# A change to a kernel

A Trainium2 kernel in raw Bass. Each change is traced through the code before it is run; then its result is given, and at the end why.

## The inputs

The reference program's inputs, by name, type and shape:

~~~text
L0_attn_x: float32 [1, 4096, 256]
L0_attn_ln_gamma: float32 [256]
L0_attn_ln_beta: float32 [256]
L0_attn_W_up: float32 [256, 256]
L0_attn_b_up: float32 [256]
L0_attn_conv_w: float32 [128, 1, 3]
L0_attn_conv_b: float32 [128]
L0_attn_W_delta: float32 [128, 128]
L0_attn_b_delta: float32 [128]
L0_attn_W_B: float32 [128, 64]
L0_attn_W_C: float32 [128, 64]
L0_attn_A_log: float32 [128, 64]
L0_attn_D: float32 [128]
L0_attn_W_down: float32 [128, 256]
L0_attn_b_down: float32 [256]
L0_ffn_gate: float32 [256, 8]
L0_ffn_experts_w1: float32 [8, 256, 1024]
L0_ffn_experts_w2: float32 [8, 1024, 256]
L0_ffn_experts_w3: float32 [8, 256, 1024]
~~~

## The kernel

This version passes the check below. Parts that the changes do not touch are left out, as marked.

~~~python
from contextlib import ExitStack
import numpy as np
import concourse.bass as bass
from concourse import mybir
P = 128
T, D, E, I, N = 4096, 256, 8, 1024, 64
NT = T // P
CH = 512
NC = T // CH
TC = CH // P
PAIRS = P // 2
QUADS = PAIRS // 4
PAIR_COUNT = NC * PAIRS
SLOT = P
FULL = 2 * T // SLOT
TILES = FULL + E - 1
KS = I // P
STEPS = KS // 2
SW = 2 * SLOT
WROW = 2 * 2 * P + D
BLOCKS = 2 * NT
BATCH = 4
BATCHES = BLOCKS // BATCH
TR = 4
H_RING, P_RING, B_RING, D_RING = 8, 8, 2, 4
EARLY_SETS, SETS = 3, 7
YH_RING = 6
EPS = 1e-5
# ... lines 29 to 35 stand in the diff
LOAD_OF = dict(step=4, out=2, rows=1, down=2, delta=2, b=2, c=2)
WORK_AFTER = dict(conv=("pairs", 10), add=("pairs", 12), tanh=("pairs", 15), sigmoid=("pairs", 17), silu=("pairs", 19),
                  right=("pairs", 20),
                  exp=("delta", 2), ln=("delta", 3),
# ... lines 40 to 81 left out
        for name, (kind, after) in WORK_AFTER.items():
# ... lines 83 to 87 left out
def mamba_and_experts(nc, x, gam, bet, w_up, b_up, conv_w, conv_b, w_dl, b_dl, w_b2, w_c2, a_log,
                      dvec, w_dn, b_dn, gate, w_all, c_ident, c_upper, c_pick, c_win, c_first,
                      c_start, c_token, out):
    with ExitStack() as ctx:
        def sb(name, shape, dt=F32):
            return ctx.enter_context(nc.sbuf_tensor(name, shape, dt))
        def sem(name):
            return ctx.enter_context(nc.semaphore(name))
        xn_d = nc.dram_tensor("xn_d", [T, D], F32).ap()
        results = nc.dram_tensor("results", [2 * T + TILES * P, D], F32).ap()
        delta_d = nc.dram_tensor("delta_d", [P, T], F32).ap()
        parts_d = nc.dram_tensor("parts_d", [2, P, T], F32).ap()
        xn = sb("xn", [P, NT, D])
# ... lines 101 to 110 left out
        a_neg = sb("a_neg", [P, PAIRS])
# ... lines 112 to 116 left out
        iota = sb("iota", [P, P])
        tiles = sb("tiles", [P, TILES])
# ... lines 119 to 142 left out
        ones, first, start, token = (hid[:, 3, a:b] for a, b in ((0, P), (P, P + E), (P + E, P + E + TILES),
# ... lines 144 to 149 left out
        def yh_row(c):
            return (YH_RING - 1 - c % YH_RING) * TC
        prob, slot_hi, slot_lo, goal = (route[:, 2 * k:2 * k + 2, :] for k in range(4))
        ring = arena[:, :].rearrange("p (r t) -> p r t", t=CH)
        colsT = (xgT[:, :, :, :].rearrange("p (x a) h t -> p x (a h t)", x=2), ring[:, 22:24, :])
        h_ring, p_ring = ring[:, 0:H_RING, :], ring[:, H_RING:H_RING + P_RING, :]
        b_ring = ring[:, H_RING + P_RING:H_RING + P_RING + B_RING, :]
# ... lines 157 to 163 stand in the diff
            return (xg, o_sb)[b % 2][:, :, :].rearrange("p s c -> p (s c)").rearrange("p (n c) -> p n c", c=P)
        def hots(b):
            home = ring[:, 8 + 2 * (b % 2):10 + 2 * (b % 2), :].rearrange("p a t -> p (a t)")
            return home[:, 0:BATCH * 2 * TILES].rearrange("p (n a h) -> p n a h", n=BATCH, a=2)
        def blocks(rep, b):
            return rep[:, b // (NT // BATCH), (b * BATCH) % NT:(b * BATCH) % NT + BATCH]
# ... lines 170 to 191 left out
        banks = [ctx.enter_context(nc.psum_tensor(f"bank{i}", [P, 512], F32)) for i in range(8)]
        a_bank, du_bank, y_bank = banks[0:2], banks[2:4], banks[4]
        gu_bank, o_bank = banks[5:7], banks[7]
        def last_bank(c, h):
            return banks[2 * (c % 2) + h]
        def bank_of(turn):
            return gu_bank[NUMBER[turn] % 2]
# ... lines 199 to 208 stand in the diff
        s_equal, s_val, s_hot, s_perm, s_placed = (sem(k) for k in ("s_equal", "s_val", "s_hot", "s_perm", "s_placed"))
        s_gatew, s_tapset = sem("s_gatew"), sem("s_tapset")
        s_cv, s_cvs, s_taps, s_first_sum, s_tanh, s_sig, s_u, s_sr = (sem(k) for k in ("s_cv", "s_cvs", "s_taps", "s_first_sum", "s_tanh", "s_sig", "s_u", "s_sr"))
        s_dp, s_bc, s_bcev, s_sp, s_dlt, s_hi = (sem(k) for k in ("s_dp", "s_bc", "s_bcev", "s_sp", "s_dlt", "s_hi"))
        s_partd = sem("s_partd")
        s_stack = [sem("s_stack0"), sem("s_stack1")]
        s_dl = [sem(f"s_dl{i}") for i in range(D_RING)]
        s_sel, s_exp, s_bm, s_scan = (sem(k) for k in ("s_sel", "s_exp", "s_bm", "s_scan"))
        s_carry, s_hc, s_red, s_gated = (sem(k) for k in ("s_carry", "s_hc", "s_red", "s_gated"))
        s_dn, s_add, s_bias = (sem(k) for k in ("s_dn", "s_add", "s_bias"))
        s_w = [sem(f"s_w{i}") for i in range(KS)]
        s_xg, s_tr = sem("s_xg"), sem("s_tr")
        s_gu, s_xgT, s_th, s_gt, s_ue, s_hid = (sem(k) for k in ("s_gu", "s_xgT", "s_th", "s_gt", "s_ue", "s_hid"))
        s_o, s_oev = sem("s_o"), sem("s_oev")
        s_res = sem("s_res")
        s_ld = [sem(f"s_ld{k}") for k in range(NC)]
        s_again = sem("s_again")
        s_st = [sem(f"s_st{k}") for k in range(4)]
        s_f, s_tf, s_mix, s_fin = (sem(k) for k in ("s_f", "s_tf", "s_mix", "s_fin"))
# ... lines 228 to 230 left out
        def ge(eng, s, n):
            if n > 0:
                eng.wait_ge(s, n)
        block = ctx.enter_context(nc.Block())
        @block.sync
        def _(sp):
            sp.dma_start(ident[:, :], c_ident).then_inc(s_first, 16)
            sp.dma_start(gsb[:, :, :], gate.rearrange("(h p) e -> p h e", p=P)).then_inc(s_first, 16)
            sp.dma_start(token[:, :], c_token).then_inc(s_first, 16)
            sp.dma_start(cpick, c_pick).then_inc(s_first, 16)
# ... lines 241 to 243 left out
            for dst, src in ((upper, c_upper), (win[:, :], c_win.rearrange("(c n) w -> n c w", c=2)),
# ... lines 245 to 247 left out
                             (a_neg[:, :], a_log.rearrange("(c n) k -> n c k", c=2)),
                             (vec[:, 0:2], gam), (vec[:, 2:4], bet), (vec[:, 4:6], b_up),
                             (vec[:, 6:9], conv_w), (vec[:, 9:10], conv_b), (vec[:, 10:11], b_dl),
# ... lines 251 to 257 stand in the diff
                sp.wait_ge(s_dlt, (c + 1) * KD)
                sp.dma_start(delta_d[:, cols(c)], stage("dlt")).then_inc(s_partd, 16)
                for n, name in enumerate(("hi", "lo")):
                    sp.dma_start(parts_d[n, :, cols(c)], stage(name)).then_inc(s_partd, 16)
            def load_stack(c):
                sp.wait_ge(s_partd, STORES * (c + 1))
# ... lines 264 to 268 left out
            def load_weights(i, steps):
# ... lines 270 to 278 left out
                with sp.Else():
                    for k in slots:
                        ge(sp, s_o, STEPS * (i - 1) + k // 2 + 1)
                        sp.sem_inc(s_w[k], 16)
# ... lines 283 to 289 left out
            sp.wait_ge(s_table, 1)
            sp.wait_ge(s_ytr, YH_RING)
            load_weights(0, (0, 1))
            sp.wait_ge(s_ytr, NC)
            load_weights(0, (2, 3))
            for s in range(PAIR_COUNT):
# ... lines 296 to 304 left out
                if s == RESULTS_AT:
                    sp.wait_ge(s_o, STEPS * TILES)
                    sp.wait_ge(s_res, 16 * TILES)
                    for c in range(EARLY_SETS):
                        load_results(c)
                if s == AGAIN_AT:
                    sp.wait_ge(s_bm, (NC - 1) * PAIRS)
                    sp.wait_ge(s_hc, (NC - 1) * PAIRS)
                    sp.wait_ge(s_partd, STORES * NC)
                    sp.wait_ge(s_red, QUADS * (NC - 1) + 1)
                if s >= AGAIN_AT and (s - AGAIN_AT) % 5 == 0 and s < AGAIN_AT + 5 * NC:
                    c = (s - AGAIN_AT) // 5
                    sp.dma_start(x_again[c], x[0, cols(c), :].rearrange("(n p) c -> p n c", p=P)).then_inc(s_again, 16)
            sp.wait_ge(s_gated, NC)
            sp.wait_ge(s_carry, NC * QUADS)
            for c in range(EARLY_SETS, SETS):
                load_results(c)
            for c in range(NC):
                sp.wait_ge(s_fin, 2 * c + 2)
                sp.dma_start(out[0, cols(c), :].rearrange("(n p) c -> p n c", p=P), out_rows(c)).then_inc(s_st[c % 4], 16)
                if c + SETS < NC:
                    load_results(c + SETS)
            for k in range(4):
# ... lines 328 to 340 stand in the diff
                                        bass.IndirectOffsetOnAxis(source[:, i:i + 1], 0)).then_inc(s_xg, 16)
            def state_by_c(s):
                c = s // PAIRS
                if s % PAIRS == 0:
                    pool.wait_ge(s_bcev, 2 * c + 2)
                if s == 0:
                    pool.wait_ge(s_perm, BATCHES)
                pool.wait_ge(s_scan, s + 1)
                ge(pool, s_red, (s - P_RING) // 4 + 1)
                pool.tensor_tensor(p_ring[:, s % P_RING, :], h_ring[:, s % H_RING, :], of_chunk(c_rep, c, 2),
                                   ALU.mult).then_inc(s_hc, 1)
            def bias_rows(c):
                pool.wait_ge(s_xst, 16 * 4)
                rows = xn[:, c * TC:(c + 1) * TC, 0:D]
                pool.tensor_tensor(rows, rows, bdn[:, :].unsqueeze(1).broadcast_to([P, TC, D]), ALU.add).then_inc(s_bias, 1)
            def hidden(i, j):
# ... lines 357 to 360 left out
                pool.tensor_tensor(hid[:, k % 4, :], gt[:, k % 2, :], ue[:, k % 2, :], ALU.mult).then_inc(s_hid, 1)
# ... lines 362 to 381 left out
            def silu_of_left(c):
# ... lines 383 to 385 left out
                pool.tensor_tensor(stage("u"), stage("thl"), stage("cv"), ALU.mult).then_inc(s_u, 1)
            def gate_of_right(c):
                pool.wait_ge(s_sig, 2 * c + 2)
                ge(pool, s_dn, 2 * (c - 1))
                pool.tensor_tensor(sr[:, c % 2, :], stage("thr"), b_rep[:, cols(c)], ALU.mult).then_inc(s_sr, 1)
            def delta_sum(c, part):
                base = KD * c
                if part == 0:
                    pool.wait_ge(s_sp, KS_P * c + 5)
                    pool.tensor_tensor(stage("dlt"), stage("dlt"), stage("ln"), ALU.add).then_inc(s_dlt, 1)
                elif part == 1:
                    pool.wait_ge(s_sp, KS_P * c + 6)
                    pool.tensor_tensor(stage("wm"), stage("wm"), stage("ex"), ALU.subtract).then_inc(s_dlt, 1)
                elif part == 2:
                    pool.wait_ge(s_dlt, base + 2)
                    pool.tensor_tensor(stage("dlt"), stage("dlt"), stage("wm"), ALU.subtract).then_inc(s_dlt, 1)
                else:
                    pool.wait_ge(s_dlt, base + 3)
                    pool.wait_ge(s_u, c + 1)
                    pool.tensor_tensor(stage("du"), stage("dlt"), stage("u"), ALU.mult).then_inc(s_dlt, 1)
            def low_part(c):
                pool.wait_ge(s_hi, c + 1)
# ... lines 408 to 420 stand in the diff
            for s in range(PAIR_COUNT):
                if s:
                    state_by_c(s - 1)
# ... lines 424 to 442 left out
            for c in range(NC):
                pool.wait_ge(s_ld[c], 32)
                pool.tensor_tensor(result_rows(c, 0), result_rows(c, 0), result_rows(c, 1), ALU.add).then_inc(s_f, 1)
        @block.scalar
        def _(act):
            def pick_columns(part):
                chosen = cpick.rearrange("p (a c) -> p a c", c=2).unsqueeze(2).broadcast_to([P, QUADS, N, 2])
                return act.activation(pick[:, part * QUADS:(part + 1) * QUADS, :].rearrange("p a (n c) -> p a n c", c=2),
                                      chosen, ACT.Identity, scale=mask[:, part:part + 1])
# ... lines 452 to 457 stand in the diff
                for h in range(2):
                    ins = act.activation(colsT[c % 2][:, h, :], banks[2 * (c % 2) + h][:, :], ACT.Copy)
                ins.then_inc(s_xev, 1)
            def evict_logits(c):
                act.wait_ge(s_logit, c + 1)
                ge(act, s_lback, c - 1)
                act.activation(logits_T[:, c % 2, :], (y_bank, o_bank)[c % 2][:, 0:P], ACT.Copy).then_inc(s_lcopy, 1)
            def make_taps():
                act.wait_ge(s_setup, 1)
                for tap in range(3):
                    act.activation(taps[:, tap, :], ident[:, :], ACT.Identity, scale=half[:, tap:tap + 1])
                act.activation(taps[:, 3, :], ident[:, :], ACT.Identity, scale=vec[:, 11:12]).then_inc(s_tapset, 1)
            act.wait_ge(s_first, 16 * FIRSTS)
            act.wait_ge(s_mask, 2)
            pick_columns(0)
            pick_columns(1).then_inc(s_pick, 1)
            roots = {0: 0, 1: 1, 3: 2, 5: 3}
# ... lines 475 to 480 stand in the diff
                evict_x(c)
                if c:
                    evict_logits(c - 1)
                if c == 5:
                    make_taps()
            def scale_rows(c):
                ge(act, s_ytr, c - YH_RING + 1)
                for n in range(c * TC, (c + 1) * TC):
                    ins = act.activation(yh[:, yh_row(c) + n % TC, :], xn[:, n, :], ACT.Identity, scale=rs2[:, n:n + 1])
                ins.then_inc(s_yh, 1)
            def evict_columns(c):
                act.wait_ge(s_ytr, c + 1)
                if c < 2:
                    act.wait_ge(s_logit, NC - 1 + c)
                ge(act, s_lr, c - 1)
                for h in range(2):
                    ins = act.activation(colsT[c % 2][:, h, :], banks[h][:, :], ACT.Identity,
                                         bias=vec[:, 2 + h:3 + h], scale=vec[:, h:h + 1])
                ins.then_inc(s_yev, 1)
            def evict_halves(c):
                left, right = half_banks(c)
                act.wait_ge(s_lr, c + 1)
                act.activation(c_rep[:, c, 2:CH + 2], left[:, :], ACT.Identity, bias=vec[:, 4:5])
                if c < NC - 1:
                    act.activation(c_rep[:, c + 1, 0:2], left[:, CH - 2:CH], ACT.Identity, bias=vec[:, 4:5])
                act.activation(b_rep[:, cols(c)], right[:, :], ACT.Identity, bias=half[:, 4:5], scale=0.5).then_inc(s_lrev, 1)
            def evict_conv(c):
                act.wait_ge(s_cv, c + 1)
                act.activation(stage("cv"), product_bank(c, "conv")[:, :], ACT.Identity, bias=half[:, 3:4]).then_inc(s_cvs, 1)
            def tap_product(c, part):
                if part == 0:
                    act.wait_ge(s_partd, STORES * c)
                    act.wait_ge(s_lrev, c + 1)
                tap = 2 - part
                act.activation(stage(("cv", "thl", "thr")[part]), of_chunk(c_rep, c, tap), ACT.Identity,
                               bias=0.0 if part else half[:, 3:4], scale=half[:, tap:tap + 1]).then_inc(s_taps, 1)
# ... lines 517 to 522 left out
            def sigmoids(c, part):
                act.wait_ge(s_tanh, 2 * c + 1 + part)
                name = ("thl", "thr")[part]
                act.activation(stage(name), stage(name), ACT.Identity, bias=1.0).then_inc(s_sig, 1)
            def softplus(c, part):
                if part == 0:
                    act.wait_ge(s_dp, c + 1)
                    act.activation(stage("ex"), product_bank(c, "delta")[:, :], ACT.Abs, bias=vec[:, 10:11]).then_inc(s_sp, 1)
                    act.activation(stage("dlt"), product_bank(c, "delta")[:, :], ACT.Relu, bias=vec[:, 10:11]).then_inc(s_sp, 1)
                elif part == 1:
                    act.wait_ge(s_sp, KS_P * c + 1)
                    act.activation(stage("ex"), stage("ex"), ACT.Exp, scale=-1.0).then_inc(s_sp, 1)
                elif part == 2:
                    act.wait_ge(s_sp, KS_P * c + 3)
                    act.activation(stage("wm"), stage("ex"), ACT.Identity, bias=1.0).then_inc(s_sp, 1)
                    act.activation(stage("ln"), stage("ex"), ACT.Ln, bias=1.0).then_inc(s_sp, 1)
                else:
                    act.wait_ge(s_sp, KS_P * c + 4)
                    act.activation(stage("wm"), stage("wm"), ACT.Identity, bias=-1.0).then_inc(s_sp, 1)
# ... lines 542 to 544 left out
            def evict_b(c):
                act.wait_ge(s_bc, 2 * c + 1)
                act.wait_ge(s_sr, c + 1)
                act.activation(b_rep[:, cols(c)], product_bank(c, "b")[:, :], ACT.Copy).then_inc(s_bcev, 1)
            def evict_c(c):
                act.wait_ge(s_bc, 2 * c + 2)
                act.activation(of_chunk(c_rep, c, 2), product_bank(c, "c")[:, :], ACT.Copy).then_inc(s_bcev, 1)
            def load_delta(s):
                c, ch = s // PAIRS, 32 * (s % 4) + 2 * ((s % PAIRS) // 4)
                if s % PAIRS == 0:
                    act.wait_ge(s_partd, STORES * (c + 1))
# ... lines 556 to 561 stand in the diff
                               ).then_inc(s_xgT, 1)
            def tanh_and_up(i, j):
                k, bank = STEPS * i + j, bank_of(("step", i, j))
                act.wait_ge(s_gu, k + 1)
                ge(act, s_gt, k)
                act.activation(th[:, :], bank[:, 0:SW], ACT.Tanh, scale=0.5).then_inc(s_th, 1)
                ge(act, s_hid, k - 1)
                act.activation(ue[:, k % 2, :], bank[:, SW:2 * SW], ACT.Copy).then_inc(s_ue, 1)
            def evict_out(i):
                act.wait_ge(s_o, STEPS * (i + 1))
                if i == 0:
                    act.wait_ge(s_placed, 5)
                ge(act, s_res, 16 * i)
                act.activation(o_sb[:, i % 2, :], o_bank[:, 0:D], ACT.Identity, scale=weight[:, i:i + 1]).then_inc(s_oev, 1)
            def save_carry(q):
                act.wait_ge(s_scan, 4 * q + 4)
# ... lines 578 to 596 left out
            act.wait_ge(s_stat, 40)
            scale_rows(0)
            evict_logits(NC - 1)
            scale_rows(1)
# ... lines 601 to 606 stand in the diff
            for part in range(2):
# ... lines 608 to 615 stand in the diff
            softplus(0, 0)
            softplus(0, 1)
            evict_b(0)
            softplus(0, 2)
            softplus(0, 3)
            evict_columns(3)
            evict_halves(2)
            evict_c(0)
            scale_rows(4)
            high_part(0)
# ... lines 626 to 648 stand in the diff
                    elif name == "tanh":
                        tanhs(c, r)
                    elif name == "sigmoid":
                        sigmoids(c, r)
                    elif name in ("exp", "ln", "less"):
                        softplus(c, 1 + ("exp", "ln", "less").index(name))
# ... lines 655 to 663 left out
            act.wait_ge(s_scan, PAIR_COUNT)
            for c in range(NC):
                act.wait_ge(s_f, c + 1)
                ge(act, s_fin, 2 * (c - 1))
                for h in range(2):
                    act.activation(last_bank(c, h)[:, :].rearrange("p (n c) -> p n c", c=D),
                                   half_rows(result_rows(c, 0), h), ACT.Tanh, scale=0.5).then_inc(s_tf, 1)
        @block.vector
        def _(v):
# ... lines 673 to 683 left out
            v.tensor_tensor(mask[:, :], quarter[:, 0:2], quarter[:, 2:4], ALU.add).then_inc(s_mask, 1)
            n_st = [0]
            def stat_step(ins):
                n_st[0] += 1
                ins.then_inc(s_stat, 1)
                v.wait_ge(s_stat, n_st[0])
# ... lines 690 to 695 left out
            for q in range(4):
                own = slice(8 * q, 8 * q + 8)
                v.wait_ge(s_x[q], 16)
                for n in range(8 * q, 8 * q + 8):
                    ins = v.bn_stats(stat[:, n, :], xn[:, n, :])
                stat_step(ins)
                for n in range(8 * q, 8 * q + 8):
                    ins = v.bn_aggr(mv[:, n, :], stat[:, n, :])
                stat_step(ins)
# ... lines 705 to 714 stand in the diff
                        v.tensor_copy(wbc[:, m, :].rearrange("p (n c) -> p n c", c=2), w_in[:, m, 0:N].unsqueeze(2).broadcast_to([P, N, 2]))
                    v.tensor_scalar(half[:, 0:3], vec[:, 6:9], 0.5, None, ALU.mult)
                    v.tensor_scalar(half[:, 3:4], vec[:, 9:10], 0.5, None, ALU.mult)
                    v.tensor_scalar(half[:, 4:5], vec[:, 5:6], 0.5, None, ALU.mult).then_inc(s_setup, 1)
            stat_step(v.tensor_tensor(ve2, mv[:, :, 1], rs, ALU.mult))
            stat_step(v.tensor_tensor(ve2, ve2, rs, ALU.mult))
            stat_step(v.tensor_scalar(ve2, ve2, EPS, None, ALU.add))
            v.wait_ge(s_root, 5)
            refine(rs2[:, :], root2, ve2)
            n_rt = [0]
            def link(ins):
                n_rt[0] += 1
                ins.then_inc(s_rt, 1)
                v.wait_ge(s_rt, n_rt[0])
# ... lines 729 to 734 left out
            m1, m2, den = small(2, NT), ring[:, 17, 32:64], ring[:, 17, 64:96]
            apart, ratio = small(3, NT), small(4, NT)
            descend = first[:, :].unsqueeze(1).broadcast_to([P, NT, E])
            for m in range(2):
                ins = v.tensor_copy(ne(lg)[:, 16 * m:16 * m + 16, :], gu_bank[m][:, :].rearrange("p (n k) -> p n k", k=32)[:, :, 0:E])
            link(ins)
            def one_hot(top, hot):
                link(v.tensor_reduce(top, ne(lg), AX.X, ALU.max))
                link(v.tensor_tensor(ne(cand), ne(lg), wide(top), ALU.is_equal))
                link(v.tensor_tensor(ne(cand), ne(cand), descend, ALU.mult))
                link(v.tensor_reduce(den, ne(cand), AX.X, ALU.max))
                link(v.tensor_tensor(ne(hot), ne(cand), wide(den), ALU.is_equal))
            one_hot(m1, hot1)
            link(v.scalar_tensor_tensor(out=lg, in0=hot1, scalar=-3.0e38, in1=lg, op0=ALU.mult, op1=ALU.add))
# ... lines 749 to 755 stand in the diff
            v.wait_ge(s_cnt, 2)
            v.wait_ge(s_ones, 1)
            link(v.tensor_tensor_scan(out=incl, data0=small(11), data1=y_bank[:, 256:512], initial=0.0,
                                      op0=ALU.mult, op1=ALU.add))
            link(v.tensor_tensor(excl, incl, y_bank[:, 256:512], ALU.subtract))
            link(v.tensor_tensor(cnt, iv[:, :, NT - 1], xv[:, :, 0], ALU.subtract))
            te = ring[:, 12:14, :].rearrange("p a t -> p (a t)")[:, 0:E * TILES].rearrange("p (e t) -> p e t", t=TILES)
            link(v.tensor_tensor(te, start[:, :].unsqueeze(1).broadcast_to([P, E, TILES]),
                                 cnt.unsqueeze(2).broadcast_to([P, E, TILES]), ALU.is_lt))
            link(v.tensor_reduce(need, te, AX.X, ALU.add))
            link(v.tensor_scalar(pad, need, float(SLOT), None, ALU.mult))
            link(v.tensor_tensor_scan(out=ends, data0=ones[:, 0:E], data1=pad, initial=0.0, op0=ALU.mult, op1=ALU.add))
            link(v.tensor_tensor(shift, ends, pad, ALU.subtract))
# ... lines 769 to 804 stand in the diff
                v.tensor_scalar(place[:, :], goals, 0.5, None, ALU.is_lt).then_inc(s_placed, 1)
                v.tensor_copy(weight[:, :], weights)
                v.wait_ge(s_placed, 1)
                v.scalar_tensor_tensor(out=place[:, :], in0=tiles[:, :], scalar=beyond[:, :], in1=place[:, :],
                                       op0=ALU.add, op1=ALU.mult).then_inc(s_placed, 1)
                v.wait_ge(s_placed, 2)
                v.scalar_tensor_tensor(out=place[:, :], in0=goals, scalar=-1.0, in1=place[:, :],
                                       op0=ALU.add, op1=ALU.add).then_inc(s_placed, 1)
                v.wait_ge(s_placed, 3)
                v.tensor_copy(dest[:, :], place[:, :]).then_inc(s_placed, 1)
                v.wait_ge(s_placed, 4)
                v.tensor_scalar(source[:, :], dest[:, :], T - 1, None, ALU.bitwise_and).then_inc(s_placed, 1)
            v.wait_ge(s_aneg, 1)
            v.tensor_scalar(a_neg[:, :], a_neg[:, :], -1.0, None, ALU.mult).then_inc(s_setup, 1)
# ... lines 819 to 835 left out
            def mult(s):
                c = s // PAIRS
                if s % PAIRS == 0:
                    v.wait_ge(s_bcev, 2 * c + 1)
# ... lines 840 to 885 left out
            def mix(c):
# ... lines 887 to 889 left out
                for h in range(2):
                    v.wait_ge(s_tf, 2 * c + h + 1)
                    v.scalar_tensor_tensor(out=chain[h], in0=chain[h], scalar=1.0, in1=half_rows(result_rows(c, 0), h),
                                           op0=ALU.add, op1=ALU.mult).then_inc(s_mix, 1)
                for h in range(2):
                    v.wait_ge(s_mix, 4 * c + h + 1)
                    v.scalar_tensor_tensor(out=chain[h], in0=chain[h], scalar=0.5,
                                           in1=half_rows(xn[:, c * TC:(c + 1) * TC, :], h),
                                           op0=ALU.mult, op1=ALU.mult).then_inc(s_mix, 1)
                for h in range(2):
                    v.wait_ge(s_mix, 4 * c + h + 3)
                    v.tensor_tensor(half_rows(out_rows(c), h), chain[h], half_rows(x_again[c], h), ALU.add).then_inc(s_fin, 1)
# ... lines 902 to 908 left out
        def _(pe):
            pe.wait_ge(s_first, 16 * FIRSTS)
            def transpose_chunk(src, n0, pair):
                for h in range(2):
                    for n in range(TC):
                        ins = pe.transpose(pair[h][:, n * P:(n + 1) * P], src[:, n0 + n, h * P:(h + 1) * P], ident[:, :])
                return ins
            def logits(c):
# ... lines 917 to 919 left out
                for h in range(2):
                    for n in range(TC):
                        ins = pe.matmul(bank[32 * n:32 * n + 32, 0:P], wide_gate[:, h, :], colsT[c % 2][:, h, n * P:(n + 1) * P],
                                        start=(h == 0), stop=(h == 1), skip_group_check=True)
                ins.then_inc(s_logit, 1)
            def logits_back(c):
                pe.wait_ge(s_lcopy, c + 1)
                pe.transpose(gu_bank[c // 4][:, (c % 4) * P:(c % 4 + 1) * P], logits_T[:, c % 2, :], ident[:, :]).then_inc(s_lback, 1)
            for k in range(TURNING):
# ... lines 929 to 935 stand in the diff
                    logits(c - 1)
                if c > 1:
                    logits_back(c - 2)
            def transpose_y(c):
                pe.wait_ge(s_yh, c + 1)
                if c == 0:
                    pe.wait_ge(s_xev, NC - 1)
                else:
                    pe.wait_ge(s_yev, c)
                transpose_chunk(yh, yh_row(c), banks[0:2]).then_inc(s_ytr, 1)
            def left_right(c, between=()):
                pe.wait_ge(s_yev, c + 1)
                if c == 0:
# ... lines 949 to 955 stand in the diff
                                        start=(h == 0), stop=(h == 1))
                    if m == 0:
                        for b in between:
                            place_batch(b)
                ins.then_inc(s_lr, 1)
            def product(c, kind):
                if kind == "conv":
                    pe.wait_ge(s_tapset, 1)
                    pe.wait_ge(s_lcopy, NC)
                    pe.wait_ge(s_lrev, c + 1)
                    for tap in range(3):
                        ins = pe.matmul(product_bank(c, kind)[:, :], taps[:, tap, :], of_chunk(c_rep, c, tap),
                                        start=(tap == 0), stop=(tap == 2))
                    ins.then_inc(s_cv, 1)
# ... lines 970 to 974 left out
                elif c == 0:
                    pe.wait_ge(s_bcev, 1)
                w = wdl[:, :] if kind == "delta" else wbc[:, "bc".index(kind), :]
                pe.matmul(product_bank(c, kind)[:, :], w, stage("u"), start=True, stop=True).then_inc(s_dp if kind == "delta" else s_bc, 1)
# ... lines 979 to 985 stand in the diff
                                    start=(b == 0 and n == 0), stop=(b == BATCHES - 1 and n == BATCH - 1))
                ins.then_inc(s_perm, 1)
            pe.wait_ge(s_cst, 16 * CONSTS)
# ... lines 989 to 996 left out
            pe.matmul(y_bank[:, 256:512], ones[:, :], small(7), start=True, stop=True).then_inc(s_cnt, 1)
# ... lines 998 to 1001 left out
            pe.wait_ge(s_setup, 1)
            product(0, "delta")
            left_right(2)
            product(0, "b")
            place_batch(0)
# ... lines 1007 to 1019 stand in the diff
            pe.wait_ge(s_pick, 1)
            pe.wait_ge(s_table, 1)
            live = {}
            def if_live(tile, products, bank, done):
# ... lines 1024 to 1029 left out
                    products().then_inc(done, 1)
                with pe.Else():
                    pe.matmul(bank[:, 0:2], ident[:, :], ident[:, 0:2], start=True, stop=True).then_inc(done, 1)
            def reduce_quad(q):
# ... lines 1034 to 1040 stand in the diff
                    pe.matmul(y_bank[:, :], taps[:, 3, :], stage("u"), start=True, stop=False, skip_group_check=True)
                for g in range(4):
                    ins = pe.matmul(y_bank[32 * g:32 * g + 32, :], win[:, 30 - 2 * i:62 - 2 * i],
                                    p_ring[:, (4 * q + g) % P_RING, :], start=False, stop=(i == QUADS - 1),
                                    skip_group_check=True)
                ins.then_inc(s_red, 1)
            def down(c, h):
                pe.wait_ge(s_gated, c + 1)
                for n in range(2):
                    ins = pe.matmul(bank_of(("down", c, h))[:, n * D:(n + 1) * D], sr[:, c % 2, (2 * h + n) * P:(2 * h + n + 1) * P],
                                    wdn[:, :], start=True, stop=True)
                ins.then_inc(s_dn, 1)
            def expert_out(k):
# ... lines 1054 to 1057 left out
                def products():
                    for m in range(2):
                        ins = pe.matmul(o_bank[:, 0:D], hid[:, k % 4, m * SLOT:(m + 1) * SLOT], wring[:, 2 * r + m, 4 * P:WROW],
# ... lines 1061 to 1063 left out
            def transpose_rows(i):
                bank = bank_of(("rows", i, 0))
                pe.wait_ge(s_xg, 16 * (i + 1))
                def products():
                    for h in range(2):
                        ins = pe.transpose(bank[:, h * SLOT:(h + 1) * SLOT], xg[:, i % 2, h * P:(h + 1) * P], ident[:, :])
                    return ins
                if_live(i, products, bank, s_tr)
            def gate_and_up(i, j):
# ... lines 1073 to 1077 left out
                def products():
                    for r in range(2):
                        for m in range(2):
                            for h in range(2):
                                ins = pe.matmul(bank[:, m * SW + r * SLOT:m * SW + (r + 1) * SLOT],
                                                wring[:, 2 * j + r, (2 * m + h) * P:(2 * m + h + 1) * P],
                                                xgT[:, i % 2, h, :], start=(h == 0), stop=(h == 1))
                    return ins
                if_live(i, products, bank, s_gu)
            def spread(s):
                c, g, i16 = s // PAIRS, s % 4, (s % PAIRS) // 4
                if s % PAIRS == 0:
# ... lines 1090 to 1096 stand in the diff
            def bank_free(n):
                if n < 2:
                    pe.wait_ge(s_lrev, NC)
# ... lines 1100 to 1109 left out
                else:
                    pe.wait_ge(s_bcev, 2 * t + 1 + "bc".index(kind))
            def turns(here):
                for turn in here:
# ... lines 1114 to 1121 left out
                        gate_and_up(t, k)
                    elif kind == "down":
                        down(t, k)
# ... lines 1125 to 1132 stand in the diff
                turns(BY_PAIR[s])
            reduce_quad(PAIR_COUNT // 4 - 1)
            turns(BY_PAIR[PAIR_COUNT])
# ... lines 1136 to 1167 left out
~~~

## The check

Each version is built for the chip and then run in the instruction-level simulator with its race detector on. The run must end, and the outputs must be finite and agree with the reference within bounds. A version can fail by a data race, a semaphore race, a deadlock, NaN or inf, wrong values, a read of memory that it has not written, or a refusal by the build. The simulator fills memory that was never written with NaN and refuses most reads of bytes that still belong to an earlier tile. The race detector takes semaphore waits and drains, with what follows from them, as order. Queue order serves between TensorE's matmuls and transposes, except in the row-tile case below; on another engine it does not order a compute instruction's write after an earlier compute instruction's read, whatever the distance. It also counts as data races, when nothing orders them, two engines on one PSUM bank and 32-partition quadrant, reads included; two matmuls from different row tiles of one tiling mode into one bank and quadrant; and two Pool instructions in which different Q7 cores both read or both write the same 16 partitions, the cores being counted from each operand's start partition. A wait on an engine's compute instruction covers its earlier compute instructions. Most reads of SBUF or PSUM bytes last written under another tensor's name are refused, padding included.

## Change 1, to the kernel above

~~~diff
--- before.py
+++ after.py
@@ -29,7 +29,7 @@
 F32, F32R, I32, U32 = mybir.dt.float32, mybir.dt.float32r, mybir.dt.int32, mybir.dt.uint32
 ALU, ACT, AX = mybir.AluOpType, mybir.ActivationFunctionType, mybir.AxisListType
 MOE_FIRST = 1
-SHARED = (1, 5, 7, 9, 11, 13, 15)
+SHARED = (5, 7, 9, 11, 13, 15)
 LONG_TILES = 67
 LONG, SHORT, EXTRA = 7, 4, 18
 STEP_PAIR, OUT_PAIR, ROWS_PAIR = ((0, 2, 4, 5), (0, 1, 2, 3)), ((3, 6, 8, 8), (4, 4, 6, 6)), (6, 2)
@@ -157,7 +157,7 @@
         dl_ring = ring[:, H_RING + P_RING + B_RING:H_RING + P_RING + B_RING + D_RING, :]
         stat = ring[:, 14, 0:6 * NT].rearrange("p (n k) -> p n k", k=6)
         mv = ring[:, 14, 192:192 + 2 * NT].rearrange("p (n k) -> p n k", k=2)
-        rs, ve, root, ve2, root2 = (ring[:, 14, 256 + NT * k:256 + NT * (k + 1)] for k in range(5))
+        rs, ve, root, ve2, root2, shift_by = (ring[:, 14, 256 + NT * k:256 + NT * (k + 1)] for k in range(6))
         def small(k, n=NT * E):
             return ring[:, 16 + k // 2, (k % 2) * 256:(k % 2) * 256 + n]
         def columns(b):
@@ -199,10 +199,10 @@
         def product_bank(c, kind):
             return bank_of((kind, c, 0)) if c else banks[7]
         def half_banks(c):
-            return banks[2:4] if c % 2 == 0 else gu_bank
+            return (y_bank, o_bank) if c == NC - 1 else banks[2:4] if c in (0, 2, 4) else gu_bank
         s_x = [sem(f"s_x{i}") for i in range(4)]
         s_first, s_cst, s_ones, s_mask, s_pick, s_xst = (sem(k) for k in ("s_first", "s_cst", "s_ones", "s_mask", "s_pick", "s_xst"))
-        s_setup, s_aneg, s_norm1, s_yh, s_stat, s_root = (sem(k) for k in ("s_setup", "s_aneg", "s_norm1", "s_yh", "s_stat", "s_root"))
+        s_setup, s_aneg, s_norm1, s_norm2, s_shift, s_yh, s_stat, s_root = (sem(k) for k in ("s_setup", "s_aneg", "s_norm1", "s_norm2", "s_shift", "s_yh", "s_stat", "s_root"))
         s_xtr, s_xev, s_ytr, s_yev = (sem(k) for k in ("s_xtr", "s_xev", "s_ytr", "s_yev"))
         s_lr, s_lrev, s_logit, s_lcopy, s_lback = (sem(k) for k in ("s_lr", "s_lrev", "s_logit", "s_lcopy", "s_lback"))
         s_rt, s_rex, s_rex2, s_cnt, s_slot, s_table = (sem(k) for k in ("s_rt", "s_rex", "s_rex2", "s_cnt", "s_slot", "s_table"))
@@ -251,7 +251,8 @@
                              (vec[:, 11:12], dvec), (bdn[:, :], b_dn.partition_broadcast(P))):
                 sp.dma_start(dst, src).then_inc(s_cst, 16)
             for q in range(4):
-                sp.wait_ge(s_norm1, 2 * q + 2)
+                sp.wait_ge(s_norm1, q + 1)
+                sp.wait_ge(s_norm2, q + 1)
                 sp.dma_start(xn_d[1024 * q:1024 * q + 1024, :].rearrange("(n p) c -> p n c", p=P),
                              xn[:, 8 * q:8 * q + 8, :]).then_inc(s_xst, 16)
             def store_parts(c):
@@ -328,13 +329,6 @@
                 sp.wait_ge(s_st[k], 16 * NC // 4)
         @block.gpsimd
         def _(pool):
-            def values_of_halves(b):
-                pool.wait_ge(s_equal, SHARED.index(b) + 1)
-                shape = [P, BATCH, TILES]
-                goals, weights = hots(b)[:, :, 0, :], hots(b)[:, :, 1, :]
-                pool.tensor_tensor(goals, weights, blocks(goal, b).unsqueeze(2).broadcast_to(shape), ALU.mult).then_inc(s_val, 1)
-                pool.wait_ge(s_val, 2 * SHARED.index(b) + 1)
-                pool.tensor_tensor(weights, weights, blocks(prob, b).unsqueeze(2).broadcast_to(shape), ALU.mult).then_inc(s_val, 1)
             def gather_rows(i):
                 ge(pool, s_tr, i)
                 pool.indirect_dma_start(xg[:, i % 2, :], None, xn_d,
@@ -408,13 +402,9 @@
                 pool.tensor_tensor(stage("lo").bitcast(F32R), stage("du"), stage("hi"), ALU.subtract).then_inc(s_dlt, 1)
             silu_of_left(0)
             gate_of_right(0)
-            pool.wait_ge(s_slot, 1)
-            values_of_halves(SHARED[0])
             for part in range(4):
                 delta_sum(0, part)
             low_part(0)
-            for b in SHARED[1:]:
-                values_of_halves(b)
             pool.wait_ge(s_placed, 5)
             pool.wait_ge(s_xst, 16 * 4)
             gather_rows(0)
@@ -452,6 +442,11 @@
             def first_root(q):
                 act.wait_ge(s_stat, 8 * q + 3)
                 act.activation(root[:, 8 * q:8 * q + 8], ve[:, 8 * q:8 * q + 8], ACT.Sqrt).then_inc(s_root, 1)
+            def normalise(q):
+                act.wait_ge(s_shift, q + 1)
+                for n in range(8 * q + TC, 8 * q + 8):
+                    ins = act.activation(xn[:, n, :], xn[:, n, :], ACT.Identity, bias=shift_by[:, n:n + 1], scale=rs[:, n:n + 1])
+                ins.then_inc(s_norm2, 1)
             def evict_x(c):
                 act.wait_ge(s_xtr, c + 1)
                 ge(act, s_logit, c - 1)
@@ -475,6 +470,8 @@
             for c in range(NC):
                 if c in roots:
                     first_root(roots[c])
+                if c % 2 == 0:
+                    normalise(c // 2)
                 if c == 7:
                     act.wait_ge(s_stat, 35)
                     act.activation(root2, ve2, ACT.Sqrt).then_inc(s_root, 1)
@@ -556,6 +553,17 @@
                 ge(act, s_exp, s - D_RING + 1)
                 act.dma_start(dl_ring[:, s % D_RING, :], delta_d[ch:ch + 2, cols(c)].unsqueeze(0).broadcast_to([N, 2, CH])
                               ).then_inc(s_dl[s % D_RING], 16)
+            def decay(s):
+                act.wait_ge(s_dl[s % D_RING], 16 * (s // D_RING + 1))
+                ge(act, s_scan, s - 1)
+                act.activation(a_bank[s % 2][:, :], dl_ring[:, s % D_RING, :], ACT.Exp,
+                               scale=a_neg[:, s % PAIRS:s % PAIRS + 1]).then_inc(s_exp, 1)
+            def values_of_halves(b):
+                act.wait_ge(s_equal, b + 1)
+                for n in range(BATCH):
+                    act.activation(hots(b)[:, n, 0, :], hots(b)[:, n, 1, :], ACT.Identity, scale=blocks(goal, b)[:, n:n + 1])
+                    ins = act.activation(hots(b)[:, n, 1, :], hots(b)[:, n, 1, :], ACT.Identity, scale=blocks(prob, b)[:, n:n + 1])
+                ins.then_inc(s_val, 1)
             def evict_rows(i):
                 act.wait_ge(s_tr, i + 1)
                 act.activation(xgT[:, i % 2, :, :].rearrange("p h t -> p (h t)"), bank_of(("rows", i, 0))[:, 0:SW], ACT.Copy
@@ -601,6 +609,8 @@
             evict_columns(0)
             scale_rows(2)
             act.activation(a_neg[:, :], a_neg[:, :], ACT.Exp).then_inc(s_aneg, 1)
+            act.wait_ge(s_rex, 1)
+            act.activation(small(4, NT), small(3, NT), ACT.Exp).then_inc(s_rex2, 1)
             evict_halves(0)
             evict_columns(1)
             evict_conv(0)
@@ -608,8 +618,6 @@
                 tanhs(0, part)
             for part in range(2):
                 sigmoids(0, part)
-            act.wait_ge(s_rex, 1)
-            act.activation(small(4, NT), small(3, NT), ACT.Exp).then_inc(s_rex2, 1)
             evict_halves(1)
             evict_columns(2)
             scale_rows(3)
@@ -626,23 +634,33 @@
             evict_columns(4)
             scale_rows(5)
             evict_halves(3)
-            for c in range(4, NC):
-                if c + 1 < NC:
-                    evict_columns(c + 1)
-                if c + 2 < NC:
-                    scale_rows(c + 2)
-                evict_halves(c)
-            act.wait_ge(s_setup, 2)
+            evict_columns(5)
             act.wait_ge(s_slot, 1)
             for s in range(D_RING - 1):
                 load_delta(s)
+            values_of_halves(5)
+            evict_halves(4)
+            scale_rows(6)
+            evict_columns(6)
+            values_of_halves(7)
+            scale_rows(7)
+            values_of_halves(9)
+            evict_halves(5)
+            values_of_halves(11)
+            evict_columns(7)
+            values_of_halves(13)
+            act.wait_ge(s_setup, 2)
+            act.wait_ge(s_yev, NC)
+            for s in range(2):
+                decay(s)
+            values_of_halves(15)
+            evict_halves(6)
+            evict_halves(7)
             for s in range(PAIR_COUNT):
                 if s + D_RING - 1 < PAIR_COUNT:
                     load_delta(s + D_RING - 1)
-                act.wait_ge(s_dl[s % D_RING], 16 * (s // D_RING + 1))
-                ge(act, s_scan, s - 1)
-                act.activation(a_bank[s % 2][:, :], dl_ring[:, s % D_RING, :], ACT.Exp,
-                               scale=a_neg[:, s % PAIRS:s % PAIRS + 1]).then_inc(s_exp, 1)
+                if s >= 2:
+                    decay(s)
                 for name, c, r in WORK[s]:
                     if name == "conv":
                         tap_product(c, r)
@@ -705,10 +723,11 @@
                 stat_step(v.tensor_scalar(ve[:, own], mv[:, own, 1], EPS, None, ALU.add))
                 v.wait_ge(s_root, q + 1)
                 refine(rs[:, own], root[:, own], ve[:, own])
-                for n in range(8 * q, 8 * q + 8):
+                v.scalar_tensor_tensor(out=shift_by[:, own], in0=mv[:, own, 0], scalar=-1.0, in1=rs[:, own],
+                                       op0=ALU.mult, op1=ALU.mult).then_inc(s_shift, 1)
+                for n in range(8 * q, 8 * q + TC):
                     ins = v.tensor_scalar(xn[:, n, :], xn[:, n, :], mv[:, n, 0:1], rs[:, n:n + 1], ALU.subtract, ALU.mult)
-                    if n % TC == TC - 1:
-                        ins.then_inc(s_norm1, 1)
+                ins.then_inc(s_norm1, 1)
                 if q == 2:
                     v.wait_ge(s_cst, 16 * CONSTS)
                     for m in range(2):
@@ -749,7 +768,15 @@
             one_hot(m2, hot2)
             v.tensor_tensor(apart, m2, m1, ALU.subtract).then_inc(s_rex, 1)
             v.tensor_tensor(msk.rearrange("p (e n) -> p n e", n=NT), ne(hot1), ne(hot2), ALU.add).then_inc(s_cnt, 1)
-            link(v.memset(small(11), 1.0))
+            v.memset(small(11), 1.0)
+            v.tensor_copy(tiles[:, :], start[:, :])
+            for k in range(2):
+                v.tensor_scalar(goal[:, k, :], token[:, :], float(k * T + 1), None, ALU.add)
+            v.wait_ge(s_rex2, 1)
+            link(v.tensor_scalar(den, ratio, 1.0, None, ALU.add))
+            link(v.reciprocal(den, den))
+            link(v.tensor_scalar(prob[:, 0, :], den, 0.5, None, ALU.mult))
+            link(v.tensor_tensor(prob[:, 1, :], prob[:, 0, :], ratio, ALU.mult))
             incl, excl, slotf, tmp = small(8), small(9), small(10), small(1)
             iv, xv, sv = (a.rearrange("p (e n) -> p e n", n=NT) for a in (incl, excl, slotf))
             cnt, pad, ends, shift, need = (ring[:, 17, 96 + 8 * k:104 + 8 * k] for k in range(5))
@@ -769,36 +796,29 @@
             link(v.tensor_tensor(shift, shift, xv[:, :, 0], ALU.subtract))
             link(v.tensor_tensor(slotf, excl, y_bank[:, 0:256], ALU.add))
             link(v.tensor_tensor(sv, sv, shift.unsqueeze(2).broadcast_to([P, E, NT]), ALU.add))
-            v.tensor_copy(tiles[:, :], start[:, :])
             for k, hot in enumerate((hot1, hot2)):
                 link(v.tensor_tensor(ne(tmp), ne(hot), slotf.rearrange("p (e n) -> p n e", n=NT), ALU.mult))
                 link(v.tensor_reduce(slot_hi[:, k, :], ne(tmp), AX.X, ALU.add))
-            whole = ring[:, 17, 320:320 + 2 * NT].rearrange("p (k n) -> p k n", k=2).bitcast(U32)
-            link(v.tensor_copy(whole, slot_hi))
-            link(v.tensor_scalar(whole, whole, P - 1, None, ALU.bitwise_and))
-            link(v.tensor_copy(slot_lo, whole))
-            link(v.tensor_tensor(slot_hi, slot_hi, slot_lo, ALU.subtract))
-            v.wait_ge(s_rex2, 1)
-            link(v.tensor_scalar(den, ratio, 1.0, None, ALU.add))
-            link(v.reciprocal(den, den))
-            link(v.tensor_scalar(prob[:, 0, :], den, 0.5, None, ALU.mult))
-            v.tensor_tensor(prob[:, 1, :], prob[:, 0, :], ratio, ALU.mult)
-            for k in range(2):
-                ins = v.tensor_scalar(goal[:, k, :], token[:, :], float(k * T + 1), None, ALU.add)
-            ins.then_inc(s_slot, 1)
+            whole = ring[:, 17, 320:320 + 2 * NT].rearrange("p (k n) -> p k n", k=2)
+            link(v.tensor_scalar(whole, slot_hi, (1.0 - P) / 2, 1.0 / P, ALU.add, ALU.mult))
+            link(v.tensor_scalar(whole, whole, 1.5 * 2.0 ** 23, None, ALU.add))
+            link(v.tensor_scalar(whole, whole, -1.5 * 2.0 ** 23, float(P), ALU.add, ALU.mult))
+            link(v.tensor_tensor(slot_lo, slot_hi, whole, ALU.subtract))
+            v.tensor_copy(slot_hi, whole).then_inc(s_slot, 1)
             def one_hots(b):
                 v.wait_ge(s_slot, 1)
                 ge(v, s_perm, b - 1)
+                shape = [P, BATCH, TILES]
+                goals, weights = hots(b)[:, :, 0, :], hots(b)[:, :, 1, :]
+                v.tensor_tensor(weights, blocks(slot_hi, b).unsqueeze(2).broadcast_to(shape),
+                                tiles[:, :].unsqueeze(1).broadcast_to(shape), ALU.is_equal).then_inc(s_equal, 1)
+                ins = v.tensor_tensor(columns(b), blocks(slot_lo, b).unsqueeze(2).broadcast_to([P, BATCH, P]),
+                                      iota[:, :].unsqueeze(1).broadcast_to([P, BATCH, P]), ALU.is_equal)
                 if b not in SHARED:
-                    for n in range(BATCH):
-                        for m, rep in enumerate((goal, prob)):
-                            v.tensor_scalar(hots(b)[:, n, m, :], tiles[:, :], blocks(slot_hi, b)[:, n:n + 1], blocks(rep, b)[:, n:n + 1],
-                                            ALU.is_equal, ALU.mult)
-                else:
-                    v.tensor_tensor(hots(b)[:, :, 1, :], blocks(slot_hi, b).unsqueeze(2).broadcast_to([P, BATCH, TILES]),
-                                    tiles[:, :].unsqueeze(1).broadcast_to([P, BATCH, TILES]), ALU.is_equal).then_inc(s_equal, 1)
-                v.tensor_tensor(columns(b), blocks(slot_lo, b).unsqueeze(2).broadcast_to([P, BATCH, P]),
-                                iota[:, :].unsqueeze(1).broadcast_to([P, BATCH, P]), ALU.is_equal).then_inc(s_hot, 1)
+                    v.wait_ge(s_equal, b + 1)
+                    v.tensor_tensor(goals, weights, blocks(goal, b).unsqueeze(2).broadcast_to(shape), ALU.mult)
+                    ins = v.tensor_tensor(weights, weights, blocks(prob, b).unsqueeze(2).broadcast_to(shape), ALU.mult)
+                ins.then_inc(s_hot, 1)
             def placed():
                 goals, weights = y_bank[:, 0:TILES], y_bank[:, TILES:2 * TILES]
                 v.wait_ge(s_perm, BATCHES)
@@ -929,7 +949,7 @@
                 pe.matmul(o_bank[:, 0:P], ident[:, :], ident[:, :], start=True, stop=True)
             pe.wait_ge(s_gatew, 1)
             for c in range(NC):
-                pe.wait_ge(s_norm1, c + 1)
+                pe.wait_ge((s_norm1, s_norm2)[c % 2], c // 2 + 1)
                 ge(pe, s_xev, c - 1)
                 transpose_chunk(xn, c * TC, banks[2 * (c % 2):2 * (c % 2) + 2]).then_inc(s_xtr, 1)
                 if c > 0:
@@ -949,7 +969,11 @@
                     pe.wait_ge(s_xev, NC)
                 elif c == 1:
                     pe.wait_ge(s_rt, 1)
-                ge(pe, s_lrev, c - 1)
+                if c == NC - 1:
+                    pe.wait_ge(s_placed, 3)
+                    pe.wait_ge(s_bcev, 2)
+                else:
+                    ge(pe, s_lrev, c if c == NC - 2 else c - 1)
                 for m, bank in enumerate(half_banks(c)):
                     for h in range(2):
                         ins = pe.matmul(bank[:, :], wup[:, h, m * P:(m + 1) * P], colsT[c % 2][:, h, :],
@@ -979,7 +1003,7 @@
             def place_batch(b):
                 pe.wait_ge(s_hot, b + 1)
                 if b in SHARED:
-                    pe.wait_ge(s_val, 2 * SHARED.index(b) + 2)
+                    pe.wait_ge(s_val, SHARED.index(b) + 1)
                 for n in range(BATCH):
                     ins = pe.matmul(y_bank[:, 0:2 * TILES], columns(b)[:, n, :],
                                     hots(b)[:, n, :, :].rearrange("p a h -> p (a h)"),
@@ -1007,13 +1031,14 @@
             transpose_y(3)
             product(0, "c")
             place_batch(1)
+            transpose_y(4)
+            left_right(3)
             place_batch(2)
             placed_to = 3
-            for c in range(3, NC):
-                if c + 1 < NC:
-                    transpose_y(c + 1)
-                left_right(c, range(placed_to, min(placed_to + 2, BATCHES)))
-                upto = min(placed_to + (5 if c == 5 else 4), BATCHES)
+            for c in range(4, NC - 1):
+                transpose_y(c + 1)
+                left_right(c, range(placed_to, placed_to + 2))
+                upto = placed_to + (5 if c == 5 else 4)
                 for b in range(placed_to + 2, upto):
                     place_batch(b)
                 placed_to = upto
@@ -1034,7 +1059,7 @@
                 i = q % QUADS
                 pe.wait_ge(s_hc, 4 * q + 4)
                 if q == 0:
-                    pe.wait_ge(s_placed, 3)
+                    pe.wait_ge(s_lrev, NC)
                 if i == 0:
                     ge(pe, s_gated, q // QUADS)
                     pe.wait_ge(s_u, q // QUADS + 1)
@@ -1090,7 +1115,7 @@
                     pe.wait_ge(s_stack[c % 2], 32 * (c // 2 + 1))
                     pe.wait_ge(s_bcev, 2)
                 if s == 0:
-                    pe.wait_ge(s_lrev, NC - 1)
+                    pe.wait_ge(s_lrev, 5)
                 ge(pe, s_bm, s - 1)
                 pe.matmul(du_bank[s % 2][:, :], pick[:, QUADS * (g % 2) + i16, :], stack[:, c % 2, g // 2, :],
                           start=True, stop=True).then_inc(s_sel, 1)
@@ -1125,8 +1150,10 @@
                     else:
                         product(t, kind)
             spread(0)
+            spread(1)
+            left_right(NC - 1)
             for s in range(PAIR_COUNT):
-                if s + 1 < PAIR_COUNT:
+                if 2 <= s + 1 < PAIR_COUNT:
                     spread(s + 1)
                 if s % 4 == 3 and s >= 7:
                     reduce_quad((s - 7) // 4)
~~~

### Trace

1. The hunks, in the diff's order.
 - `SHARED` drops 1, leaving six batches.
 - `shift_by` is a sixth 32-column strip of ring row 14.
 - `half_banks` changes: chunks 0, 2, 4 use banks 2-3, chunk 7 uses `(y_bank, o_bank)`, the rest use `gu_bank`. `s_norm2` and `s_shift` are new.
 - The `xn_d` store waits on both norm semaphores.
 - Pool loses `values_of_halves` and the `s_slot` wait.
 - ACT gains `normalise`, `decay` and `values_of_halves`; its `s_rex2` exp moves up, and its tail before the pair loop is reordered.
 - Vector writes `shift_by`, normalises half of the rows, computes `prob` and `goal` early, derives `slot_lo` in fp32, and has a new `one_hots`.
 - PE gets new waits for transposes, `left_right`, `place_batch`, `reduce_quad` and `spread`; `left_right(7)` follows `spread(1)`.

2. Space and extent of `shift_by`. With NT = 32 and k = 5 the strip is columns 416 to 447 of row 14, inside 512. `stat` is columns 0-191, `mv` 192-255, and the other five strips run 256-415. There is no overlap.

3. Is `normalise` fed? For q = 0, Vector writes `shift_by[:, 0:8]` with `s_shift`, and ACT waits `s_shift` 1. That wait covers Vector's earlier `bn_stats` reads of `xn` and the `rs` values. ACT writes rows 4..7 and Vector rows 0..3, so they are disjoint. ACT computes rs·x − mean·rs, the same value as the old subtract and multiply. At c = 2, 4, 6 `normalise(1)`, `(2)`, `(3)` follow `first_root` at c = 1, 3, 5, so each root precedes the shift that needs it. PE chunk c waits `(s_norm1, s_norm2)[c % 2]` for c//2+1: chunk 5 waits `s_norm2` 3, which is q = 2, rows 20-23. This matches.

4. The early exp. Vector stops at `v.wait_ge(s_rex2, 1)`, and ACT waits only `s_rex` 1, which Vector has already incremented. ACT's preceding `evict_columns(0)` needs `s_ytr` 1 and `s_logit` 7; the exact PE lines between are left out, but neither wait depends on `s_rex2`. No cycle is visible. The unlinked `memset(small(11))` is covered by the later `link` on `den`, before the scan reads it.

5. The fp32 rounding. For slot 128q + r, (slot − 63.5)/128 = q + (r − 63.5)/128, whose fractional offset stays within ±0.4961. Adding and removing 1.5·2^23 gives q exactly, then ·128. `slot_lo` = r. `slot_hi` is overwritten after the linked subtraction has read it. The values are right and ordered, and the author's `link` supplies the write-after-read order here.

6. Does the new order of ACT and PE deadlock? PE for c = 4 runs `transpose_y(5)`, `left_right(4)` with batches 3, 4, then 5, 6. Batch 5 needs `s_val` 1; ACT's `values_of_halves(5)` needs `s_equal` 6, so one_hots(5) and `s_perm` 4, which is batch 3, issued inside `left_right(4)`. For c = 5: `transpose_y(6)` needs `s_yh` 7 and `s_yev` 6, both before or just after `values_of_halves(5)` on ACT; then batches 7, 8, then 9, 10, 11. `values_of_halves(7)` follows `evict_columns(6)`, which needs `s_ytr` 7, already issued. For c = 6: `left_right(6)` needs `s_yev` 7 and `s_lrev` 6. `evict_halves(5)` follows values 9, whose one-hots need `s_perm` 8, batch 7. Then batches 12, 13 and 14, 15. Values 13 follow `evict_columns(7)`, fed by `transpose_y(7)`. Values 15 need `s_perm` 14, batch 13. Every wait is reachable.

7. Chunk 7 in `y_bank` and `o_bank`. `pe.wait_ge(s_placed, 3)` covers Vector's reads of `goals` and `weights`, and `s_bcev` 2 covers the ACT reads of bank 7. `reduce_quad(0)` waits `s_lrev` NC before writing `y_bank`. `decay(0)` and `decay(1)` write banks 0 and 1 after `s_yev` NC, so the transposed columns have left. `spread(0)` writes bank 2 after `s_lrev` 5, which covers chunk 4; chunks 5 to 7 do not use banks 2-3. These hold.

8. Now `values_of_halves` on ACT, for b = 5, n = 0. It waits `s_equal` 6, which orders Vector's mask write. The first instruction reads `hots(b)[:, n, 1, :]` and writes `hots(b)[:, n, 0, :]`. The second, `ins = act.activation(hots(b)[:, n, 1, :], hots(b)[:, n, 1, :], ...)`, writes the very bytes that the first reads. Is anything between them? There is no wait, no increment and no drain; only the last instruction of the n loop increments `s_val`. The check says that queue order on an engine other than TensorE does not order a write after an earlier read. The removed Pool version had `pool.wait_ge(s_val, 2 * SHARED.index(b) + 1)` exactly there, after an increment on the product that read the mask. That wait left with the block, and nothing replaced it. For b = 5, buffer 5 % 2 = 1 puts this in ring rows 10-11: TILES = 64 + 7 = 71, so the conflict covers 71 fp32 columns in each of 128 partitions.

9. The same shape on Vector, met earlier, for b = 0 (not in `SHARED`). `v.wait_ge(s_equal, b + 1)` orders the mask write before its first reader. Then `v.tensor_tensor(goals, weights, ...)` reads `weights`, and `ins = v.tensor_tensor(weights, weights, ...)` overwrites `weights`. Between the two stands nothing. The `s_equal` wait precedes both, so it cannot cover the first one's read. The old non-shared path wrote `goal` and `prob` products with separate `tensor_scalar` instructions from `tiles`, with no read of `hots`, so this hazard is new. It recurs for b = 1, 2, 3, 4, 6, 8, 10, 12 and 14.

10. Could another wait order that pair indirectly? A wait orders only what follows it, and the later instruction is immediately next in the same queue. No other engine can supply the order. The Trainium skill's page on VectorE describes a pipeline flush as a start-to-start gap and not a visibility fence, and the check's detector takes only semaphore waits and drains as order.

11. Operand legality of the new ACT forms: `scale=` takes a [128, 1] SBUF slice, and all operands of `normalise` and `values_of_halves` are fp32 in SBUF. The 3-D Vector products use broadcast inputs in SBUF. Nothing there suggests a refusal.

12. Weighing: semaphore counts, banks, values and progress all hold on the printed lines. The unordered overwrite of `weights` on Vector at b = 0 is present on every schedule, and the ACT one at b = 5 follows. The forecast is a data race, met first in `one_hots(0)`.

Verdict before the run: it fails with a data race (chance of passing: 8 in 100).

### Result

The version passed the check. It also gave the right result on a Trainium2 chip.

## Why change 1 passed

A near version produced NaN or inf:

~~~text
NonfiniteError: results has 3584 nan elements, 2.734375%
~~~

From that version to this one:

~~~diff
--- before.py
+++ after.py
@@ -802,6 +802,6 @@
             whole = ring[:, 17, 320:320 + 2 * NT].rearrange("p (k n) -> p k n", k=2)
             link(v.tensor_scalar(whole, slot_hi, (1.0 - P) / 2, 1.0 / P, ALU.add, ALU.mult))
-            link(v.tensor_scalar(whole, whole, 2.0 ** 23, None, ALU.add))
-            link(v.tensor_scalar(whole, whole, -2.0 ** 23, float(P), ALU.add, ALU.mult))
+            link(v.tensor_scalar(whole, whole, 1.5 * 2.0 ** 23, None, ALU.add))
+            link(v.tensor_scalar(whole, whole, -1.5 * 2.0 ** 23, float(P), ALU.add, ALU.mult))
             link(v.tensor_tensor(slot_lo, slot_hi, whole, ALU.subtract))
             v.tensor_copy(slot_hi, whole).then_inc(s_slot, 1)
~~~

The place that breaks most easily is the fp32 rounding of slots to tiles. `(1.0 - P) / 2` and `1.0 / P` turn slot 128q + r into q + (r − 63.5)/128, an offset of at most 0.4961 either way. Adding `1.5 * 2.0 ** 23` keeps the sum where fp32 values are 1 apart on both sides, so the nearest one is q exactly.

The near version added `2.0 ** 23`. In tile 0, slots 0 to 63 give a negative term, and just below 2^23 fp32 values are 0.5 apart. Slots 0 to 31 lie below −0.25 and round to −0.5, so `whole` becomes −64. No entry of `tiles` equals that, so these 32 assignments get no goal and their rows of `results` are likely never written. The message fits: 3584 / 256 = 14 rows, and 3584 at 2.734375% is a region of 131072 elements, 512 rows of 256, one chunk of one choice. The other 18 lost rows likely lie in the other choice's half (not run). The deciding rule is fp32 spacing, applied to the code's constants; the NaN fill is the check's.

The unlinked overwrite of `weights` was not reported. The Trainium skill's VectorE page describes a pipe flush after each operation, but adds that a next operation that is not held starts earlier; its warning there concerns read-after-write. The chip run was right.

The trace in hindsight. Step 12 built its forecast of a data race on steps 8, 9 and 10, and that forecast went wrong. Step 9 took `ins = v.tensor_tensor(weights, weights, ...)` after `v.tensor_tensor(goals, weights, ...)` as a certain race, and step 8 did the same for the two `act.activation` calls. Both pairs are in the passing version, so neither is a fault that the check reports. The wording that queue order "does not order a write after an earlier read" supports the forecast; why the detector accepts these pairs is not shown. Step 10 used a page's remark on data visibility, which concerns a read after a write, against a write after a read. The same page says that only a held operation waits for all earlier ones to finish, so it does not settle this pair either way.

Step 5 reached the right result for the rounding, but gave only the offset. It did not say that tile 0's negative terms need a constant away from 2^23, which is the real risk; the value `1.5 * 2.0 ** 23` printed in the diff shows it.

To carry over. When an integer mask is replaced by adding and subtracting a large fp32 constant, check the spacing on both sides of the constant for the smallest, negative inputs. Do not call an in-place overwrite certain to fail when it reads and writes the very bytes that the same engine's earlier instruction reads: both such pairs are in the passing version.
